# A change to a kernel

A Trainium2 kernel in raw Bass for eight cores. Each change is traced through the code before it is run; then its result is given, and at the end why.

## The inputs

From the reference program:

~~~python
kernel_name = 'mk_prb_d1_jaxref_1024_a71427'
def setup_inputs(seed: int = 0):
    np.random.seed(seed)
    _w = jnp.asarray
    def _L0_attn_setup():
        import jax, jax.numpy as jnp
        import numpy as np
        H = 1024
        NH = 16
        HD = H // NH
        key = jax.random.key(seed)
        ks = jax.random.split(key, 9)
        s = 0.02
        return {'hidden_states': jax.random.normal(ks[0], (2, 2048, H), dtype=jnp.float32), 'Wq': jax.random.normal(ks[1], (H, H), dtype=jnp.float32) * s, 'bq': jnp.zeros((H,), dtype=jnp.float32), 'Wk': jax.random.normal(ks[2], (H, H), dtype=jnp.float32) * s, 'bk': jnp.zeros((H,), dtype=jnp.float32), 'Wv': jax.random.normal(ks[3], (H, H), dtype=jnp.float32) * s, 'bv': jnp.zeros((H,), dtype=jnp.float32), 'Wo': jax.random.normal(ks[4], (H, H), dtype=jnp.float32) * s, 'bo': jnp.zeros((H,), dtype=jnp.float32)}
    _L0_attn_in = _L0_attn_setup()
    def _L0_ffn_setup():
        import jax, jax.numpy as jnp
        import numpy as np
        B, N, D = (4, 2048, 1024)
        SPARSITY = 0.01
        key = jax.random.key(seed)
        k1, k2, k3 = jax.random.split(key, 3)
        x = jax.random.normal(k1, (B, N, D), dtype=jnp.float32)
        spatial = jax.random.normal(k2, (D, D), dtype=jnp.float32) * 0.02
        freq = jnp.fft.fft(spatial, axis=-1)
        k = int(D * SPARSITY)
        mag = jnp.abs(freq)
        kth = jax.lax.top_k(mag, k)[0][:, -1:]
        w_sparse = jnp.where(mag >= kth, freq, 0.0 + 0j)
        bias = jax.random.normal(k3, (D,), dtype=jnp.float32) * 0.01
        return {'x': x, 'w_freq_real': jnp.real(w_sparse).astype(jnp.float32), 'w_freq_imag': jnp.imag(w_sparse).astype(jnp.float32), 'bias': bias}
    _L0_ffn_in = _L0_ffn_setup()
    _d = {
        "L0_attn_hidden_states": _L0_attn_in["hidden_states"],
        "L0_attn_Wq": _L0_attn_in["Wq"],
        "L0_attn_bq": _L0_attn_in["bq"],
        "L0_attn_Wk": _L0_attn_in["Wk"],
        "L0_attn_bk": _L0_attn_in["bk"],
        "L0_attn_Wv": _L0_attn_in["Wv"],
        "L0_attn_bv": _L0_attn_in["bv"],
        "L0_attn_Wo": _L0_attn_in["Wo"],
        "L0_attn_bo": _L0_attn_in["bo"],
        "L0_ffn_w_freq_real": _L0_ffn_in["w_freq_real"],
        "L0_ffn_w_freq_imag": _L0_ffn_in["w_freq_imag"],
        "L0_ffn_bias": _L0_ffn_in["bias"],
    }
    _x0 = _d["L0_attn_hidden_states"]
    _d["L0_attn_hidden_states"] = jax.random.normal(jax.random.fold_in(jax.random.key(seed), 1), (8, 4096, 1024), dtype=_x0.dtype)
    del _x0
    return _d
~~~

## The kernel

This version passes the check below. Parts that the changes do not touch are left out, as marked.

~~~python
import contextlib
import numpy as np
import concourse.bass as bass
import concourse.mybir as mybir
from concourse.bass_utils import run_bass_kernel_spmd
F32 = mybir.dt.float32
F16 = mybir.dt.float16
AF = mybir.ActivationFunctionType
ALU = mybir.AluOpType
T = 4096
D = 1024
NPAIR = 8
NG = 64
NST = 16
NSTEP = NG * NST
NTT = T // 128
NP = 5
LN64 = float(np.log(64.0))
SLOTS_A_PHASE = 6.7
SLOTS_FIRST = 7.4
FEW_ADDED = 14
NBIG = 24
BIG_FROM = 124
Z_SLOTS = 5.0
OVERDRAW = 2.7
ONE_PASS = 2
NROW = 192 - 8 * ONE_PASS
CHORE_A_PHASE = 1.2
NXH = 6
AHEAD = 4
NXT = 7
FIRST_F = 20
EARLY_Q = (56, 57, 58, 59)
def pair_of(g):
    return g // 8
def added(g):
    return FEW_ADDED if g < 16 else NST
def d1_kinds(cp):
    return [("D1", cp + 2 * c, a) for a in range(8) for c in range(2)]
def d2_kinds(r):
    return [("D2", r, b, pp) for b in range(2) for pp in range(2)]
class Plan:
    def __init__(self):
        self.jobs = []
        self.head = []
        self.slots = []
        self.done = []
        self.chores = []
        self.chore_ord = {}
        self.z_at = {}
        self.tail = []
        self.fil_ord = {}
        self.con_ord = {}
        self.key_ord = {}
        self.where = {}
        self.bank = {}
        self.before = {}
        self.holder = [None] * 7
        self._build()
    @staticmethod
    def n_slots(kind):
        return {"V": 16, "F": 9, "D1": 4, "D2": 8, "O1": 6, "O2": 2, "OF": 8}.get(kind[0], 8)
    def all_of(self, kind):
        return self.n_slots(kind) * self.cost(kind)
    @staticmethod
    def cost(kind):
        return 0.5 if kind[0] in ("V", "D2") else 1.0
    def _begin(self, kind, bank=0):
        self.jobs.append(kind)
        j = len(self.jobs) - 1
        self.where[kind] = j
        self.bank[j] = bank
        self.before[j] = self.holder[bank]
        self.holder[bank] = j
        return j
    def _end(self, j):
        if self.jobs[j][0] != "Z":
            self.fil_ord[j] = len(self.fil_ord)
        if self.jobs[j][0] == "K" and self.jobs[j][1] == 0:
            self.key_ord[j] = len(self.key_ord)
        else:
            self.con_ord[j] = len(self.con_ord)
    def _build(self):
# ... lines 84 to 95 left out
        todo = []
        dft = []
        for cp in range(2):
# ... lines 99 to 103 left out
        back = dft + [("V", 1, b) for b in range(16)]
# ... lines 105 to 108 left out
        first = []
        ended_at, chore_at = {}, {}
        now, at, credit, time = None, 0, 0.0, 0.0
        self.last_on_s2 = self.holder[1]
        def job_ready(kind, s):
            if kind[0] == "D1":
                cp = kind[1] % 2
                return chore_at.get(("U", cp, kind[2], 5 if cp else 3), s) < s - 2
            if kind[0] == "D2":
                return chore_at.get(("W", kind[1], 9), s) < s - 3
            if kind[0][0] == "O":
                need = [("Q", 56), ("Q", 57), ("V", 3, 15), ("K", 7, 1), ("F", 15)]
                return all(ended_at.get(k, s) < s - 10 for k in need)
            if kind[0] == "Q" and kind[1] in EARLY_Q:
                return ended_at.get(("V", 3, 15), s) < s
            return True
        def chore_ready(c, s):
            if c[0] == "U":
                if c[2] >= 2:
                    need = [("D1", c[1], c[2] - 2), ("D1", c[1] + 2, c[2] - 2)]
                else:
                    need = d1_kinds(0)[-4:] if c[1] else []
                n = 8 * c[1] + c[2]
                if n >= 9 and ended_at.get(("D2", 2, 1, 1), s) > s - 4:
                    return False
                if n >= 2 and chore_at.get(("U", *divmod(n - 2, 8), 1), s) > s - 4:
                    return False
            else:
                need = d1_kinds(c[1] % 2)
                if c[1] >= 2:
                    need = need + d2_kinds(c[1] - 2)
                elif c[1] == 1:
                    need = need + d2_kinds(2)
            return all(ended_at.get(k, s) < s for k in need)
        for s in range(NSTEP):
            g, d = divmod(s, NST)
            p, qs = divmod(g, 8)
            if d == 0:
                if g == 48:
                    first += [("K", 7, 0), ("K", 7, 1)] + [("Q", i) for i in EARLY_Q]
                    back += [("O1", i) for i in range(8 * ONE_PASS, 64)]
# ... lines 150 to 154 left out
                    first.append(("Q", g + 2))
                if p < 6 or (p == 6 and qs >= 2):
                    first.append(("K", p + 1, qs))
            if p == 7 and qs >= 1 and d == 4:
                back += [("OF" if qs - 1 < ONE_PASS else "O2", 8 * (qs - 1) + i) for i in range(8)]
            mine, here, ended = [], [], []
            if s >= NST and s % 2 == 0:
                a_phase = SLOTS_FIRST if s < 256 else SLOTS_A_PHASE
                credit = min(credit + a_phase, a_phase)
                time = min(time + CHORE_A_PHASE, 2.0)
            while todo and chore_ready(todo[0], s) and time > 0.0:
                c = todo.pop(0)
                time -= 0.7 if c[0] == "W" and c[2] < 6 else 0.42
                chore_at[c] = s
                self.chore_ord[c] = len(self.chore_ord)
                mine.append(c)
            if s >= NST and d == 2:
                assert now is None
                credit -= Z_SLOTS if g <= 16 else 2.5
                self.z_at[s] = self._begin(("Z", g - 1))
                self._end(self.z_at[s])
            elif s >= NST and (s % 2 == 0 or now is None and p == 7 and not first
                               and back and back[0][0] == "O2"):
                if now is None:
                    pick = next((q for q in (first, back) if q and job_ready(q[0], s)
                                 and (d or self.all_of(q[0]) <= credit + OVERDRAW)), None)
                    if pick is not None:
                        now, at = self._begin(pick.pop(0)), 0
                if now is not None:
                    kind = self.jobs[now]
                    n = self.n_slots(kind) - at
                    if d and n * self.cost(kind) > credit + OVERDRAW:
                        n = min(n, (self.n_slots(kind) + 1) // 2)
                    here = [(now, at + i) for i in range(n)]
                    credit -= n * self.cost(kind)
                    at += n
                    if at == self.n_slots(kind):
                        self._end(now)
                        ended.append(now)
                        ended_at[kind] = s
                        now = None
            self.chores.append(mine)
            self.slots.append(here)
            self.done.append(ended)
        assert not todo
        assert now is None or self.jobs[now][0][0] == "O"
        self.open_at_end = (now, at)
# ... lines 202 to 204 left out
        for kind in back:
# ... lines 206 to 215 left out
        self.ended_at = ended_at
# ... lines 217 to 221 left out
            for a, b in zip(parts, parts[1:]):
                assert self.row_of[(a, r)] + NXH <= self.row_of[(b, r)]
        for g in range(2, NG):
            assert ended_at[("Q", g)] < NST * g - 2
        for p in range(1, 8):
            assert ended_at[("K", p, 7)] < 8 * NST * p - 2
        for v in range(1, 4):
            for i in range(16):
                assert ended_at[("V", v, i)] < 16 * NST * v + i - 2
def build_nc():
    plan = Plan()
    jobs = plan.jobs
    nc = bass.Bass("TRN2", target_bir_lowering=False, dynamic_dma_scratch_size=8192)
    x_d = nc.dram_tensor("x", [T, D], F32, kind="ExternalInput").ap()
    wq_d = nc.dram_tensor("wq", [128, 8, 1024], F32, kind="ExternalInput").ap()
    wk_d = nc.dram_tensor("wk", [128, 8, 1024], F32, kind="ExternalInput").ap()
    wv_d = nc.dram_tensor("wv", [128, 4, 2048], F32, kind="ExternalInput").ap()
    wo_d = nc.dram_tensor("wo", [128, 8, 1024], F32, kind="ExternalInput").ap()
    bqk_d = nc.dram_tensor("bqkT", [128, 16], F32, kind="ExternalInput").ap()
    bo_d = nc.dram_tensor("bo_row", [1, D], F32, kind="ExternalInput").ap()
    fb_d = nc.dram_tensor("fb_row", [1, D], F32, kind="ExternalInput").ap()
    bv_d = nc.dram_tensor("bv_row", [4, 512], F32, kind="ExternalInput").ap()
    wr_d = nc.dram_tensor("wr", [128, 8, 1024], F32, kind="ExternalInput").ap()
    wi_d = nc.dram_tensor("wi", [128, 8, 1024], F32, kind="ExternalInput").ap()
    tw_d = nc.dram_tensor("twid", [128, 6144], F16, kind="ExternalInput").ap()
    ident_d = nc.dram_tensor("ident", [128, 128], F16, kind="ExternalInput").ap()
    eb_d = nc.dram_tensor("eb", [128, 128], F16, kind="ExternalInput").ap()
    one_d = nc.dram_tensor("ones", [128, 64], F16, kind="ExternalInput").ap()
    out_d = nc.dram_tensor("out", [T, D], F32, kind="ExternalOutput").ap()
    part_d = nc.dram_tensor("part_scr", [64, 128, 512], F32, kind="Internal").ap()
    def sb(name, cols, dt=F16):
        return nc.alloc_sbuf_tensor(name, [128, cols], dt).ap()
    XNT = sb("xnt", 8 * T)
    SL = sb("slots", 9 * 4096)
    KB = sb("kbuf", 2 * 4096)
    QB = sb("qbuf", 3 * 512)
    PB = sb("pbuf", NP * 2048)
    PSB = sb("psum_p", 2 * 2048)
    WKB = sb("wkb", 2 * 1024)
    WQB = sb("wqb", 2 * 1024)
    WVB = sb("wvb", 2048)
    XH = sb("xh", NXH * 512, F32)
    RT = sb("rt", 512, F32)
    POS = sb("po_copy", 512, F32)
    R16 = sb("r16", 16, F32)
    BVB = sb("bvb", 512)
    BZ = sb("bz", 1024)
    EB = sb("ebt", 128)
    ID = sb("identt", 128)
    ONE = sb("onest", 64)
    BQK = sb("bqkt", 16, F32)
    ST = sb("st", 2 * 12, F32)
    MV = sb("mv", 8 * 2, F32)
    LNV = sb("lnv", 8, F32)
    RSTD = sb("rstd", 8, F32)
    NMR = sb("nmr", 8, F32)
    EPSB = sb("epsb", 1, F32)
    def slot(i):
        return SL[:, i * 4096:(i + 1) * 4096]
    def ot(p):
        return slot(8 if p == 0 else p - 1)
    def pbuf(s):
        return PB[:, (s % NP) * 2048:(s % NP + 1) * 2048]
    def psb(g):
        return PSB[:, (g % 2) * 2048:(g % 2 + 1) * 2048]
    def qbuf(g):
        if g == 63:
            return WVB[:, 0:512]
        if g in EARLY_Q:
            return WVB[:, (g - EARLY_Q[0]) * 512:(g - EARLY_Q[0] + 1) * 512]
        return QB[:, (g % 3) * 512:(g % 3 + 1) * 512]
    def kbuf(p):
        return KB[:, (p % 2) * 4096:(p % 2 + 1) * 4096]
    def row_at(n):
        if n < BIG_FROM:
            return n % NXH, n // NXH
        return NXH + (n - BIG_FROM) % NBIG, (n - BIG_FROM) // NBIG
# ... lines 299 to 304 left out
    def xh(n):
        return XH[:, (n % NXH) * 512:(n % NXH + 1) * 512]
    MM = SL[:, 6 * 4096:8 * 4096]
    GB = SL[:, 2 * 4096:4 * 4096]
    TMP = SL[:, 4 * 4096:4 * 4096 + 2048]
    TW = SL[:, 4 * 4096 + 2048:6 * 4096]
    WB = [WVB, TMP]
    xh16 = XH.bitcast(F16)
    EO = [xh16[:, i * 512:(i + 1) * 512] for i in range(2)]
    UB = xh16[:, 1024:3072]
    x_a = SL[:, 2 * 4096:5 * 4096 + 2048].bitcast(F32)
    XT = [x_a[:, i * 1024:(i + 1) * 1024] for i in range(NXT)]
    XN = [SL[:, 5 * 4096 + 2048 + i * 1024:5 * 4096 + 3072 + i * 1024] for i in range(2)]
    def ub(c, a):
        return UB[:, ((a % 2) * 2 + c) * 512:((a % 2) * 2 + c + 1) * 512]
    def tw(r, cc):
        return TW[:, (2 * r + cc) * 768:(2 * r + cc + 1) * 768]
    def gq(c, q):
        return GB[:, c * 4096 + q * 1024:c * 4096 + (q + 1) * 1024]
    def vq(c, rho):
        return {0: gq(c, 0), 1: TMP[:, 0:1024], 2: gq(c, 1), 3: TMP[:, 1024:2048]}[rho]
    def part(ap, m):
        return ap.rearrange("p (c m k) -> p m c k", c=2, m=2)[:, m]
    ps = [nc.alloc_psum_tensor(f"pS{i}", [128, 1024], F32).ap() for i in range(3)]
    po = nc.alloc_psum_tensor("pO", [128, 512], F32).ap()
    pf = [nc.alloc_psum_tensor("pF", [128, 512], F32).ap(),
          ps[2][:, 512:1024], ps[2][:, 0:512], ps[0][:, 0:512], ps[0][:, 512:1024],
          ps[1][:, 0:512], ps[1][:, 512:1024]]
    ptr = ps[2][:, 0:512].bitcast(F16)
    def sbuf_of(u):
        return u % 2 if u < 2 * NST else (u - 2 * NST + 2) % 3
    def last_user(u):
        return next(w for w in range(u - 1, -1, -1) if sbuf_of(w) == sbuf_of(u))
    with contextlib.ExitStack() as stack:
        def sem(name):
            return stack.enter_context(nc.semaphore(name))
# ... lines 341 to 346 left out
        s_wv = sem("wv_in")
# ... lines 348 to 362 left out
        s_sc = sem("scores")
        s_ex = sem("exps")
        s_pv = sem("pv")
        s_add = sem("adds")
        s_z = sem("sums")
        s_nrm = sem("norm")
        s_poc = sem("po_copied")
        s_fil = sem("filler")
        s_con2 = sem("consumed")
        blk = stack.enter_context(nc.Block())
        def wait_normed(eng, t):
            if t % 2:
                eng.wait_ge(s_xo, t // 2 + 1)
            else:
                eng.wait_ge(s_xn, t // 2 + 1)
        def wait_consumed(eng, j):
            if j in plan.key_ord:
                eng.wait_ge(s_key, plan.key_ord[j] + 1)
            else:
                eng.wait_ge(s_con2, plan.con_ord[j] + 1)
        def adds_at(s):
            g, d = divmod(s, NST)
            return sum(added(i) - 1 for i in range(g)) + min(max(d, 1), added(g) - 1)
        @blk.tensor
        def _(te):
            def transposes(t):
                wait_normed(te, t)
                if t >= 1:
                    te.wait_ge(s_xt, t)
                for j in range(8):
                    at = 512 * (j % 2) + j // 2
                    last = te.transpose(ptr[:, j * 128:(j + 1) * 128],
                                        XN[t % 2][:, at:at + 509:4], ID)
                last.then_inc(s_tp, 1)
# ... lines 397 to 467 left out
            def scores(u):
                g, kc = divmod(u, 32)
                p = pair_of(g)
                if kc == 0:
                    te.wait_ge(s_con2, plan.con_ord[plan.where[("Q", g)]] + 1)
                    if g % 8 == 0 and g > 0:
                        te.wait_ge(s_con2, plan.con_ord[plan.where[("K", p, 7)]] + 1)
                if g == 0 and kc % 4 == 0:
                    wait_consumed(te, plan.where[("K", 0, kc // 4)])
                if u == 2 * NST:
                    te.wait_ge(s_xt, NTT)
                    wait_consumed(te, plan.last_on_s2)
                elif u >= 2:
                    te.wait_ge(s_ex, last_user(u) + 1)
                k, q, b = kbuf(p), qbuf(g), ps[sbuf_of(u)]
                te.matmul(b[:, 0:512], k[0:64, kc * 128:(kc + 1) * 128], q[0:64, :],
                          start=True, stop=True)
                te.matmul(b[:, 512:1024], k[64:128, kc * 128:(kc + 1) * 128], q[64:128, :],
                          start=True, stop=True, tile_position=(64, 0)).then_inc(s_sc, 1)
            def values(u):
                g, kc = divmod(u, 32)
                p = pair_of(g)
                te.wait_ge(s_ex, u + 1)
                if kc == 0 and g >= 1:
                    te.wait_ge(s_poc, g)
                if g % 16 == 0 and kc % 2 == 0:
                    te.wait_ge(s_con2, plan.con_ord[plan.where[("V", p // 2, kc // 2)]] + 1)
                v, b = slot(p)[:, kc * 128:(kc + 1) * 128], po
                e = pbuf(u // 2)[:, (u % 2) * 1024:(u % 2 + 1) * 1024]
                te.matmul(b[0:64, :], v[:, 0:64], e[:, 0:512], start=(kc == 0), stop=(kc == 31),
                          skip_group_check=True)
                mm = te.matmul(b[64:128, :], v[:, 64:128], e[:, 512:1024], start=(kc == 0),
                               stop=(kc == 31), tile_position=(0, 64), skip_group_check=True)
                if u % 2 == 1:
                    mm.then_inc(s_pv, 1)
            def sums(j):
                g = jobs[j][1]
                b = pf[plan.bank[j]]
                wait_consumed(te, plan.before[j])
                te.wait_ge(s_add, adds_at(NST * g + NST - 1))
                te.wait_ge(s_ex, 2 * NST * (g + 1))
                parts = [psb(g)] + [pbuf(NST * g + d) for d in range(added(g), NST)]
                last = 2 * len(parts) - 1
                for n in range(2 * len(parts)):
                    e = parts[n // 2][:, (n % 2) * 1024:(n % 2 + 1) * 1024]
                    te.matmul(b[0:64, :], ONE, e[:, 0:512], start=(n == 0), stop=(n == last),
                              skip_group_check=True)
                    mm = te.matmul(b[64:128, :], ONE, e[:, 512:1024], start=(n == 0),
                                   stop=(n == last), tile_position=(0, 64), skip_group_check=True)
                mm.then_inc(s_z, 1)
            def step(s):
                scores(2 * s)
                scores(2 * s + 1)
                if s % 2:
                    for u in range(2 * s - 6, 2 * s - 2):
                        values(u)
                elif s in plan.z_at:
                    sums(plan.z_at[s])
                for j, i in plan.slots[s]:
                    filler(j, i)
            te.wait_ge(s_id, 16)
            for t in range(NTT):
                transposes(t)
# ... lines 531 to 558 left out
            for i in range(16):
                filler(vb, i)
            scores(31)
            for s in range(NST, NSTEP):
                step(s)
            now, at = plan.open_at_end
            for j in plan.tail:
                for i in range(at if j == now else 0, plan.n_slots(jobs[j])):
                    filler(j, i)
            for u in range(2 * NSTEP - 4, 2 * NSTEP):
                values(u)
            sums(plan.z_last)
            for j in plan.last:
# ... lines 572 to 574 left out
        def _(sc):
            sc.dma_start(out=ID, in_=ident_d).then_inc(s_id, 16)
            sc.dma_start(out=EB, in_=eb_d).then_inc(s_con, 16)
            sc.dma_start(out=ONE, in_=one_d).then_inc(s_con, 16)
            sc.dma_start(out=BQK, in_=bqk_d).then_inc(s_con, 16)
            def rstd(t):
                c = t % 8
                sc.wait_ge(s_st, 3 * (t + 2))
                sc.activation(LNV[:, c:c + 2], MV[:, 2 * c + 1:2 * c + 4:2], AF.Ln,
                              bias=EPSB).then_inc(s_rs, 1)
                sc.wait_ge(s_rs, t + 1)
                if t >= 8:
                    wait_normed(sc, t - 8)
                    wait_normed(sc, t - 7)
                sc.activation(RSTD[:, c:c + 2], LNV[:, c:c + 2], AF.Exp,
                              scale=-0.5).then_inc(s_rs, 1)
            def normed(t):
                c = t % 8
                sc.wait_ge(s_nm, t // 2 + 1)
                if t >= 2:
                    sc.wait_ge(s_tp, t - 1)
                sc.activation(XN[t % 2], XT[t % NXT], AF.Identity, bias=NMR[:, c:c + 1],
                              scale=RSTD[:, c:c + 1]).then_inc(s_xo, 1)
            def first_keys(b):
                j = plan.where[("K", 0, b)]
                if b == 0:
                    sc.wait_ge(s_con, 3 * 16)
                sc.wait_ge(s_fil, plan.fil_ord[j] + 1)
                sc.activation(kbuf(0)[:, b * 512:(b + 1) * 512], pf[plan.bank[j]], AF.Identity,
                              bias=BQK[:, 8:9]).then_inc(s_key, 1)
            def exps(u):
                s = u // 2
                if u % 2 == 0 and s >= NP:
                    sc.wait_ge(s_pv, s - NP + 1)
                    if (s - NP) % NST < added((s - NP) // NST):
                        sc.wait_ge(s_add, adds_at(s - NP))
                    else:
                        sc.wait_ge(s_z, (s - NP) // NST + 1)
                sc.wait_ge(s_sc, u + 1)
                sc.activation(pbuf(s)[:, (u % 2) * 1024:(u % 2 + 1) * 1024], ps[sbuf_of(u)], AF.Exp,
                              bias=-LN64, scale=0.125).then_inc(s_ex, 1)
            sc.wait_ge(s_ms, 2)
            rstd(0)
            for t in range(NTT + 4):
                if t >= 5 and t % 4 == 1:
                    first_keys(t // 4 - 1)
                if t % 2 == 0 and t < NTT:
                    normed(t + 1)
                if t < NTT:
                    sc.wait_ge(s_tp, t + 1)
                    sc.activation(XNT.rearrange("p (j t) -> p j t", j=8)[:, :, t * 128:(t + 1) * 128],
                                  ptr.rearrange("p (j t) -> p j t", j=8),
                                  AF.Copy).then_inc(s_xt, 1)
                if t >= 6:
                    exps(t - 6)
                if t % 2 == 0 and t + 2 < NTT:
                    rstd(t + 2)
            for u in range(30, 2 * NSTEP):
                exps(u)
        @blk.vector
        def _(v):
            v.memset(BZ, 0.0).then_inc(s_ms, 1)
            v.memset(EPSB, 1e-5).then_inc(s_ms, 1)
            def stats(t):
                x, c = XT[t % NXT], t % 8
                v.wait_ge(s_x[t % NXT], (t // NXT + 1) * 16)
                o = ST[:, (t % 2) * 12:(t % 2 + 1) * 12]
                v.bn_stats(o[:, 0:6], x[:, 0:512]).then_inc(s_st, 1)
                v.bn_stats(o[:, 6:12], x[:, 512:1024]).then_inc(s_st, 1)
                v.wait_ge(s_st, 3 * t + 2)
                if t >= 8:
                    wait_normed(v, t - 8)
                v.bn_aggr(MV[:, 2 * c:2 * c + 2], o).then_inc(s_st, 1)
            def consume(j):
                kind, b = jobs[j], pf[plan.bank[j]]
                v.wait_ge(s_fil, plan.fil_ord[j] + 1)
                if kind[0] == "K":
                    p, tb = kind[1:]
                    op = v.tensor_scalar(kbuf(p)[:, tb * 512:(tb + 1) * 512], b,
                                         BQK[:, 8 + p:9 + p], None, ALU.add)
                elif kind[0] == "Q":
                    p = kind[1] // 8
                    op = v.tensor_scalar(qbuf(kind[1]), b, BQK[:, p:p + 1], None, ALU.add)
                elif kind[0] == "V":
                    g2, tt = kind[1:]
                    dst = SL[:, 2 * g2 * 4096:(2 * g2 + 2) * 4096].rearrange(
                        "p (r k c) -> p k r c", r=2, k=32)[:, 2 * tt:2 * tt + 2]
                    op = v.tensor_tensor(dst, b.rearrange("p (k r c) -> p k r c", k=2, r=2),
                                         BVB.rearrange("p (k r c) -> p k r c", k=2, r=2), ALU.add)
                elif kind[0] == "D1":
                    r, a = kind[1:]
                    q, cc = divmod(a, 2)
                    op = v.tensor_copy(gq(r // 2, q)[:, cc * 512:(cc + 1) * 512], b)
                elif kind[0] == "D2":
                    r, nb, pp = kind[1:]
                    jm = 2 * r + nb
                    dst = MM[:, jm * 1024:(jm + 1) * 1024].rearrange(
                        "p (k r) -> p r k", r=4)[:, 2 * pp:2 * pp + 2]
                    op = v.tensor_scalar_mul(dst, b.rearrange("p (r k) -> p r k", r=2), 1.0 / D)
                else:
                    n = plan.row_of[kind]
                    b_at, use = row_at(n)
                    v.wait_ge(s_hl[b_at], (use + 1) * 16)
                    op = v.tensor_tensor(row_buf(n), b, row_buf(n), ALU.add)
                op.then_inc(s_con2, 1)
            def chore(c):
                n = plan.chore_ord[c]
                if n >= 1:
                    v.wait_ge(s_dft, n)
                if c[0] == "U":
                    cp, a, i = c[1:]
                    n = 8 * cp + a
                    ws = WB[n % 2].rearrange("p (m q c) -> p m q c", m=2, q=4)
                    if i == 0:
                        v.wait_ge(s_w[n % 2], 32 * (n // 2 + 1))
                    if i < 2:
                        if i == 0 and (cp or a >= 2):
                            prev = ("D1", cp + 2, a - 2) if a >= 2 else ("D1", 2, 6 + a)
                            v.wait_ge(s_fil, plan.fil_ord[plan.where[prev]] + 1)
                        op = v.tensor_tensor(EO[i].rearrange("p (m c) -> p m c", m=2),
                                             ws[:, :, i], ws[:, :, i + 2],
                                             ALU.subtract if cp else ALU.add)
                    elif cp == 0:
                        op = v.tensor_tensor(ub(i - 2, a), EO[0], EO[1],
                                             ALU.subtract if i == 3 else ALU.add)
                    else:
                        k, m = divmod(i - 2, 2)
                        op = v.tensor_tensor(ub(k, a)[:, m * 256:(m + 1) * 256],
                                             EO[0][:, m * 256:(m + 1) * 256],
                                             EO[1][:, (1 - m) * 256:(2 - m) * 256],
                                             ALU.add if k == m else ALU.subtract)
                else:
                    r, i = c[1:]
                    k = r // 2
                    t0, t1 = TMP[:, 0:1024], TMP[:, 1024:2048]
                    if i == 0 and r:
                        prev = ("D2", {2: 0, 1: 2, 3: 1}[r], 1, 1)
                        v.wait_ge(s_fil, plan.fil_ord[plan.where[prev]] + 1)
                    if i == 0:
                        v.wait_ge(s_con2, plan.con_ord[plan.where[("D1", r % 2 + 2, 7)]] + 1)
                    if i < 4:
                        lo, hi = gq(k, i // 2), gq(k, i // 2 + 2)
                        op = v.tensor_tensor(hi if i % 2 else (t1 if i else t0), lo, hi,
                                             ALU.subtract if i % 2 else ALU.add)
                    elif i < 6:
                        op = v.tensor_tensor(gq(k, i - 4), t0, t1,
                                             ALU.subtract if i == 5 else ALU.add)
                    else:
                        w, m = divmod(i - 6, 2)
                        op = v.tensor_tensor(part((t1 if w else t0), m), part(gq(k, 2), m),
                                             part(gq(k, 3), 1 - m),
                                             ALU.add if w == m else ALU.subtract)
                op.then_inc(s_dft, 1)
            def norm(j):
                g = jobs[j][1]
                p, qs = divmod(g, 8)
                v.wait_ge(s_z, g + 1)
                v.transpose(RT, pf[plan.bank[j]]).then_inc(s_con2, 1)
                v.wait_ge(s_con2, plan.con_ord[j] + 1)
                v.reciprocal(R16, RT[:, 0:512:32]).then_inc(s_nrm, 1)
                v.wait_ge(s_nrm, 3 * g + 1)
                v.transpose(RT.rearrange("p (b c) -> p b c", c=32),
                            R16.unsqueeze(2).to_broadcast([128, 16, 32])).then_inc(s_nrm, 1)
                v.wait_ge(s_nrm, 3 * g + 2)
                if g < NG - 1:
                    v.wait_ge(s_poc, g + 1)
                else:
                    v.wait_ge(s_pv, NSTEP)
                v.tensor_tensor(ot(p)[:, qs * 512:(qs + 1) * 512], POS if g < NG - 1 else po, RT,
                                ALU.mult).then_inc(s_nrm, 1)
            def copy_po(g):
                v.wait_ge(s_pv, NST * (g + 1))
                if g >= 1:
                    v.wait_ge(s_nrm, 3 * g)
                v.tensor_copy(POS, po).then_inc(s_poc, 1)
            def add(s):
                g, d = divmod(s, NST)
                if d == 1:
                    v.wait_ge(s_ex, 2 * s + 2)
                    if g >= 2:
                        v.wait_ge(s_z, g - 1)
                    v.tensor_tensor(psb(g), pbuf(s - 1), pbuf(s), ALU.add).then_inc(s_add, 1)
                elif 1 < d < added(g):
                    v.wait_ge(s_ex, 2 * s + 2)
                    v.wait_ge(s_add, adds_at(s) - 1)
                    v.tensor_tensor(psb(g), psb(g), pbuf(s), ALU.add).then_inc(s_add, 1)
            def normed(t):
                c = t % 8
                v.wait_ge(s_rs, t + 2)
                if t >= 2:
                    v.wait_ge(s_tp, t - 1)
                v.tensor_scalar(XN[t % 2], XT[t % NXT], MV[:, 2 * c:2 * c + 1], RSTD[:, c:c + 1],
                                ALU.subtract, ALU.mult).then_inc(s_xn, 1)
# ... lines 768 to 779 left out
            for t in range(NTT + 5):
# ... lines 781 to 783 left out
                if t == 5:
                    v.wait_ge(s_con, 3 * 16)
                    v.wait_ge(s_wv, 48)
                if 5 <= t:
                    for j in plan.head[t - 5]:
# ... lines 789 to 791 left out
                    stats(t + 3)
                if t >= 8 and t % 2 == 0:
                    add((t - 8) // 2)
            for s in range(15, NSTEP):
                for j in plan.done[s]:
                    if jobs[j][0] == "V" and jobs[j][2] == 0:
                        v.wait_ge(s_wv, (jobs[j][1] + 1) * 48)
                    consume(j)
                if s % NST == 1:
                    copy_po(s // NST - 1)
                if s in plan.z_at:
                    norm(plan.z_at[s])
                add(s)
                for c in plan.chores[s]:
                    chore(c)
            for j in plan.tail:
                consume(j)
            norm(plan.z_last)
# ... lines 810 to 820 left out
            def tile(d, r):
                return d[(r // 2) * 128:(r // 2 + 1) * 128, (r % 2) * 512:(r % 2 + 1) * 512]
# ... lines 823 to 843 left out
                sp.dma_start(out=tile(out_d, r) if kind in ("O2", "OF") else part_d[r],
                             in_=row_buf(n)).then_inc(s_hs[row_at(n)[0]], 16)
# ... lines 846 to 849 left out
            def fil(kind):
                return plan.fil_ord[plan.where[kind]] + 1
# ... lines 852 to 864 left out
            def load_wk(p):
                if p >= 2:
                    gp.wait_ge(s_fil, fil(("K", p - 2, 7)))
                gp.dma_start(out=WKB[:, (p % 2) * 1024:(p % 2 + 1) * 1024],
                             in_=wk_d[:, p, :]).then_inc(s_wk[p % 2], 16)
# ... lines 870 to 929 left out
    def by_column(w, n):
        return np.ascontiguousarray(
            np.asarray(w, f).T[feature].reshape(8, 128, n, D // n).transpose(1, 2, 0, 3).reshape(128, n, 8 * D // n))
# ... lines 933 to 960 left out
~~~

## The check

Each version is built for the chip and then run in the instruction-level simulator with its race detector on. The run must end, and the outputs must be finite and agree with the reference within bounds. A version can fail by a data race, a semaphore race, a deadlock, NaN or inf, wrong values, a read of memory that it has not written, or a refusal by the build. The simulator fills memory that was never written with NaN and refuses most reads of bytes that still belong to an earlier tile.

## Change 1, to the kernel above

~~~diff
--- before.py
+++ after.py
@@ -14,20 +14,23 @@
 NST = 16
 NSTEP = NG * NST
 NTT = T // 128
-NP = 5
+NP = 6
+HEAD_TILES = 32
+NPER = (2 * NSTEP - HEAD_TILES) // 3
 LN64 = float(np.log(64.0))
-SLOTS_A_PHASE = 6.7
-SLOTS_FIRST = 7.4
+SLOTS_FIRST = 4.6
+SLOTS_A_PERIOD = 4.7
+PHASE = 8.0
 FEW_ADDED = 14
 NBIG = 24
 BIG_FROM = 124
-Z_SLOTS = 5.0
+Z_SLOTS = 2.0
 OVERDRAW = 2.7
 ONE_PASS = 2
 NROW = 192 - 8 * ONE_PASS
-CHORE_A_PHASE = 1.2
-NXH = 6
-AHEAD = 4
+CHORE_A_PERIOD = 1.0
+NXH = 4
+AHEAD = 2
 NXT = 7
 FIRST_F = 20
 EARLY_Q = (56, 57, 58, 59)
@@ -35,6 +38,15 @@
     return g // 8
 def added(g):
     return FEW_ADDED if g < 16 else NST
+def unit_of(u):
+    return (u - HEAD_TILES) // 3
+def exps_to(u):
+    if u < HEAD_TILES:
+        return u + 1
+    k, i = divmod(u - HEAD_TILES, 3)
+    return HEAD_TILES + 2 * k + (2 if i == 2 else 1)
+def issued_in(u):
+    return unit_of(u) if (u - HEAD_TILES) % 3 == 2 else unit_of(u) - 1
 def d1_kinds(cp):
     return [("D1", cp + 2 * c, a) for a in range(8) for c in range(2)]
 def d2_kinds(r):
@@ -43,9 +55,10 @@
     def __init__(self):
         self.jobs = []
         self.head = []
-        self.slots = []
-        self.done = []
-        self.chores = []
+        self.phases = {}
+        self.done = {}
+        self.chores = {}
+        self.valued = {}
         self.chore_ord = {}
         self.z_at = {}
         self.tail = []
@@ -113,12 +126,12 @@
         def job_ready(kind, s):
             if kind[0] == "D1":
                 cp = kind[1] % 2
-                return chore_at.get(("U", cp, kind[2], 5 if cp else 3), s) < s - 2
+                return chore_at.get(("U", cp, kind[2], 5 if cp else 3), s) < s - 1
             if kind[0] == "D2":
-                return chore_at.get(("W", kind[1], 9), s) < s - 3
+                return chore_at.get(("W", kind[1], 9), s) < s - 2
             if kind[0][0] == "O":
                 need = [("Q", 56), ("Q", 57), ("V", 3, 15), ("K", 7, 1), ("F", 15)]
-                return all(ended_at.get(k, s) < s - 10 for k in need)
+                return all(ended_at.get(k, s) < s - 7 for k in need)
             if kind[0] == "Q" and kind[1] in EARLY_Q:
                 return ended_at.get(("V", 3, 15), s) < s
             return True
@@ -129,9 +142,9 @@
                 else:
                     need = d1_kinds(0)[-4:] if c[1] else []
                 n = 8 * c[1] + c[2]
-                if n >= 9 and ended_at.get(("D2", 2, 1, 1), s) > s - 4:
+                if n >= 9 and ended_at.get(("D2", 2, 1, 1), s) > s - 3:
                     return False
-                if n >= 2 and chore_at.get(("U", *divmod(n - 2, 8), 1), s) > s - 4:
+                if n >= 2 and chore_at.get(("U", *divmod(n - 2, 8), 1), s) > s - 3:
                     return False
             else:
                 need = d1_kinds(c[1] % 2)
@@ -140,10 +153,18 @@
                 elif c[1] == 1:
                     need = need + d2_kinds(2)
             return all(ended_at.get(k, s) < s for k in need)
-        for s in range(NSTEP):
-            g, d = divmod(s, NST)
-            p, qs = divmod(g, 8)
-            if d == 0:
+        def pick_from(k):
+            for q in (first, back):
+                if q and job_ready(q[0], k) and self.all_of(q[0]) <= credit + OVERDRAW:
+                    return q
+            return None
+        group, zg, done_v, o2_from = -1, 0, 27, {}
+        for k in range(-1, NPER):
+            c = HEAD_TILES + 3 * k
+            while group < min(c + 3, 2 * NSTEP - 1) // 32:
+                group += 1
+                g = group
+                p, qs = divmod(g, 8)
                 if g == 48:
                     first += [("K", 7, 0), ("K", 7, 1)] + [("Q", i) for i in EARLY_Q]
                     back += [("O1", i) for i in range(8 * ONE_PASS, 64)]
@@ -155,47 +176,81 @@
                     first.append(("Q", g + 2))
                 if p < 6 or (p == 6 and qs >= 2):
                     first.append(("K", p + 1, qs))
-            if p == 7 and qs >= 1 and d == 4:
-                back += [("OF" if qs - 1 < ONE_PASS else "O2", 8 * (qs - 1) + i) for i in range(8)]
-            mine, here, ended = [], [], []
-            if s >= NST and s % 2 == 0:
-                a_phase = SLOTS_FIRST if s < 256 else SLOTS_A_PHASE
-                credit = min(credit + a_phase, a_phase)
-                time = min(time + CHORE_A_PHASE, 2.0)
-            while todo and chore_ready(todo[0], s) and time > 0.0:
-                c = todo.pop(0)
-                time -= 0.7 if c[0] == "W" and c[2] < 6 else 0.42
-                chore_at[c] = s
-                self.chore_ord[c] = len(self.chore_ord)
-                mine.append(c)
-            if s >= NST and d == 2:
-                assert now is None
-                credit -= Z_SLOTS if g <= 16 else 2.5
-                self.z_at[s] = self._begin(("Z", g - 1))
-                self._end(self.z_at[s])
-            elif s >= NST and (s % 2 == 0 or now is None and p == 7 and not first
-                               and back and back[0][0] == "O2"):
-                if now is None:
-                    pick = next((q for q in (first, back) if q and job_ready(q[0], s)
-                                 and (d or self.all_of(q[0]) <= credit + OVERDRAW)), None)
-                    if pick is not None:
-                        now, at = self._begin(pick.pop(0)), 0
-                if now is not None:
-                    kind = self.jobs[now]
-                    n = self.n_slots(kind) - at
-                    if d and n * self.cost(kind) > credit + OVERDRAW:
-                        n = min(n, (self.n_slots(kind) + 1) // 2)
-                    here = [(now, at + i) for i in range(n)]
-                    credit -= n * self.cost(kind)
-                    at += n
-                    if at == self.n_slots(kind):
-                        self._end(now)
-                        ended.append(now)
-                        ended_at[kind] = s
-                        now = None
-            self.chores.append(mine)
-            self.slots.append(here)
-            self.done.append(ended)
+            if k in o2_from:
+                q = o2_from[k] - 56
+                back += [("OF" if q < ONE_PASS else "O2", 8 * q + i) for i in range(8)]
+            rate = SLOTS_FIRST if c < 512 else SLOTS_A_PERIOD
+            credit = min(credit + rate, PHASE)
+            time = min(time + CHORE_A_PERIOD, 2.5)
+            mine, items, ended = [], [], []
+            while todo and chore_ready(todo[0], k) and time > 0.0:
+                e = todo.pop(0)
+                time -= 0.7 if e[0] == "W" and e[2] < 6 else 0.42
+                chore_at[e] = k
+                self.chore_ord[e] = len(self.chore_ord)
+                mine.append(e)
+            left = PHASE
+            need = max(0, c - 4 - done_v)
+            z_lag = 0 if added(zg) < NST else 2
+            z_due = zg < NG - 1 and 32 * zg + 31 <= c + 1 - z_lag
+            in_use = False
+            if now is None and not z_due:
+                q = pick_from(k)
+                if q is not None and (self.all_of(q[0]) <= left - need or need == 0):
+                    now, at = self._begin(q.pop(0)), 0
+            if now is not None:
+                kind = self.jobs[now]
+                n = self.n_slots(kind) - at
+                items += [("f", now, at + i) for i in range(n)]
+                credit -= n * self.cost(kind)
+                left -= n * self.cost(kind)
+                self._end(now)
+                ended.append(now)
+                ended_at[kind] = k
+                now, in_use = None, True
+            n = c + 2 - done_v
+            if n < 4 and not in_use:
+                n = c + 1 - done_v
+            n = min(n, max(need, int(left)), 31 - done_v % 32 if done_v % 32 < 31 else 32)
+            if n >= 2 or need:
+                for u in range(done_v + 1, done_v + 1 + n):
+                    items.append(("v", u))
+                    self.valued[u] = k
+                done_v += n
+                left -= n
+            if z_due and not in_use and done_v >= 32 * zg + 31:
+                j = self._begin(("Z", zg))
+                self._end(j)
+                self.z_at[k] = j
+                items.append(("z", j))
+                credit -= Z_SLOTS
+                left -= 2 + 2 * (NST - added(zg))
+                if zg >= 56:
+                    o2_from[k + 2] = zg
+                zg += 1
+            elif not in_use and left >= 2:
+                q = pick_from(k)
+                if q is not None:
+                    kind = q[0]
+                    cost = self.all_of(kind)
+                    if cost <= left + 0.01 or left >= 3.9:
+                        q.pop(0)
+                        j = self._begin(kind)
+                        n = self.n_slots(kind)
+                        if cost > left + 0.01:
+                            n = (n + 1) // 2
+                        items += [("f", j, i) for i in range(n)]
+                        credit -= n * self.cost(kind)
+                        if n == self.n_slots(kind):
+                            self._end(j)
+                            ended.append(j)
+                            ended_at[kind] = k
+                        else:
+                            now, at = j, n
+            self.chores[k] = mine
+            self.phases[k] = items
+            self.done[k] = ended
+        self.first_left = done_v + 1
         assert not todo
         assert now is None or self.jobs[now][0][0] == "O"
         self.open_at_end = (now, at)
@@ -222,12 +277,12 @@
             for a, b in zip(parts, parts[1:]):
                 assert self.row_of[(a, r)] + NXH <= self.row_of[(b, r)]
         for g in range(2, NG):
-            assert ended_at[("Q", g)] < NST * g - 2
+            assert ended_at[("Q", g)] < issued_in(32 * g) - 1
         for p in range(1, 8):
-            assert ended_at[("K", p, 7)] < 8 * NST * p - 2
+            assert ended_at[("K", p, 7)] < issued_in(256 * p) - 1
         for v in range(1, 4):
             for i in range(16):
-                assert ended_at[("V", v, i)] < 16 * NST * v + i - 2
+                assert ended_at[("V", v, i)] < self.valued[512 * v + 2 * i]
 def build_nc():
     plan = Plan()
     jobs = plan.jobs
@@ -281,7 +336,10 @@
     def ot(p):
         return slot(8 if p == 0 else p - 1)
     def pbuf(s):
-        return PB[:, (s % NP) * 2048:(s % NP + 1) * 2048]
+        return weights(2 * s, 2)
+    def weights(u, n):
+        at = (u + 4) % (2 * NP) * 1024
+        return PB[:, at:at + n * 1024]
     def psb(g):
         return PSB[:, (g % 2) * 2048:(g % 2 + 1) * 2048]
     def qbuf(g):
@@ -325,16 +383,16 @@
         return {0: gq(c, 0), 1: TMP[:, 0:1024], 2: gq(c, 1), 3: TMP[:, 1024:2048]}[rho]
     def part(ap, m):
         return ap.rearrange("p (c m k) -> p m c k", c=2, m=2)[:, m]
-    ps = [nc.alloc_psum_tensor(f"pS{i}", [128, 1024], F32).ap() for i in range(3)]
+    ps_two = nc.alloc_psum_tensor("pS01", [128, 2048], F32).ap()
+    ps_one = nc.alloc_psum_tensor("pS2", [128, 1024], F32).ap()
+    ps = [ps_two[:, 0:1024], ps_two[:, 1024:2048], ps_one]
     po = nc.alloc_psum_tensor("pO", [128, 512], F32).ap()
     pf = [nc.alloc_psum_tensor("pF", [128, 512], F32).ap(),
           ps[2][:, 512:1024], ps[2][:, 0:512], ps[0][:, 0:512], ps[0][:, 512:1024],
           ps[1][:, 0:512], ps[1][:, 512:1024]]
     ptr = ps[2][:, 0:512].bitcast(F16)
     def sbuf_of(u):
-        return u % 2 if u < 2 * NST else (u - 2 * NST + 2) % 3
-    def last_user(u):
-        return next(w for w in range(u - 1, -1, -1) if sbuf_of(w) == sbuf_of(u))
+        return u % 2 if u < HEAD_TILES else (u - HEAD_TILES) % 3
     with contextlib.ExitStack() as stack:
         def sem(name):
             return stack.enter_context(nc.semaphore(name))
@@ -474,11 +532,13 @@
                         te.wait_ge(s_con2, plan.con_ord[plan.where[("K", p, 7)]] + 1)
                 if g == 0 and kc % 4 == 0:
                     wait_consumed(te, plan.where[("K", 0, kc // 4)])
-                if u == 2 * NST:
+                if u == HEAD_TILES + 2:
                     te.wait_ge(s_xt, NTT)
                     wait_consumed(te, plan.last_on_s2)
+                elif u > HEAD_TILES + 1:
+                    te.wait_ge(s_ex, exps_to(u - 3))
                 elif u >= 2:
-                    te.wait_ge(s_ex, last_user(u) + 1)
+                    te.wait_ge(s_ex, exps_to(u - 2))
                 k, q, b = kbuf(p), qbuf(g), ps[sbuf_of(u)]
                 te.matmul(b[:, 0:512], k[0:64, kc * 128:(kc + 1) * 128], q[0:64, :],
                           start=True, stop=True)
@@ -487,7 +547,7 @@
             def values(u):
                 g, kc = divmod(u, 32)
                 p = pair_of(g)
-                te.wait_ge(s_ex, u + 1)
+                te.wait_ge(s_ex, exps_to(u))
                 if kc == 0 and g >= 1:
                     te.wait_ge(s_poc, g)
                 if g % 16 == 0 and kc % 2 == 0:
@@ -505,7 +565,7 @@
                 b = pf[plan.bank[j]]
                 wait_consumed(te, plan.before[j])
                 te.wait_ge(s_add, adds_at(NST * g + NST - 1))
-                te.wait_ge(s_ex, 2 * NST * (g + 1))
+                te.wait_ge(s_ex, exps_to(32 * g + 31))
                 parts = [psb(g)] + [pbuf(NST * g + d) for d in range(added(g), NST)]
                 last = 2 * len(parts) - 1
                 for n in range(2 * len(parts)):
@@ -515,16 +575,14 @@
                     mm = te.matmul(b[64:128, :], ONE, e[:, 512:1024], start=(n == 0),
                                    stop=(n == last), tile_position=(0, 64), skip_group_check=True)
                 mm.then_inc(s_z, 1)
-            def step(s):
-                scores(2 * s)
-                scores(2 * s + 1)
-                if s % 2:
-                    for u in range(2 * s - 6, 2 * s - 2):
-                        values(u)
-                elif s in plan.z_at:
-                    sums(plan.z_at[s])
-                for j, i in plan.slots[s]:
-                    filler(j, i)
+            def phase(k):
+                for item in plan.phases[k]:
+                    if item[0] == "v":
+                        values(item[1])
+                    elif item[0] == "z":
+                        sums(item[1])
+                    else:
+                        filler(item[1], item[2])
             te.wait_ge(s_id, 16)
             for t in range(NTT):
                 transposes(t)
@@ -559,13 +617,19 @@
             for i in range(16):
                 filler(vb, i)
             scores(31)
-            for s in range(NST, NSTEP):
-                step(s)
+            for k in range(-1, NPER):
+                c = HEAD_TILES + 3 * k
+                if k >= 0:
+                    scores(c + 2)
+                if k + 1 < NPER:
+                    scores(c + 3)
+                    scores(c + 4)
+                phase(k)
             now, at = plan.open_at_end
             for j in plan.tail:
                 for i in range(at if j == now else 0, plan.n_slots(jobs[j])):
                     filler(j, i)
-            for u in range(2 * NSTEP - 4, 2 * NSTEP):
+            for u in range(plan.first_left, 2 * NSTEP):
                 values(u)
             sums(plan.z_last)
             for j in plan.last:
@@ -602,16 +666,25 @@
                 sc.wait_ge(s_fil, plan.fil_ord[j] + 1)
                 sc.activation(kbuf(0)[:, b * 512:(b + 1) * 512], pf[plan.bank[j]], AF.Identity,
                               bias=BQK[:, 8:9]).then_inc(s_key, 1)
-            def exps(u):
-                s = u // 2
-                if u % 2 == 0 and s >= NP:
+            def wait_weights_free(s):
+                if s >= NP:
                     sc.wait_ge(s_pv, s - NP + 1)
                     if (s - NP) % NST < added((s - NP) // NST):
                         sc.wait_ge(s_add, adds_at(s - NP))
                     else:
                         sc.wait_ge(s_z, (s - NP) // NST + 1)
+            def exps(u):
+                if u % 2 == 0:
+                    wait_weights_free(u // 2)
                 sc.wait_ge(s_sc, u + 1)
-                sc.activation(pbuf(s)[:, (u % 2) * 1024:(u % 2 + 1) * 1024], ps[sbuf_of(u)], AF.Exp,
+                sc.activation(weights(u, 1), ps[sbuf_of(u)], AF.Exp,
+                              bias=-LN64, scale=0.125).then_inc(s_ex, 1)
+            def exps_two(u):
+                wait_weights_free(u // 2)
+                if u % 2:
+                    wait_weights_free(u // 2 + 1)
+                sc.wait_ge(s_sc, u + 2)
+                sc.activation(weights(u, 2), ps_two, AF.Exp,
                               bias=-LN64, scale=0.125).then_inc(s_ex, 1)
             sc.wait_ge(s_ms, 2)
             rstd(0)
@@ -629,8 +702,11 @@
                     exps(t - 6)
                 if t % 2 == 0 and t + 2 < NTT:
                     rstd(t + 2)
-            for u in range(30, 2 * NSTEP):
+            for u in range(30, HEAD_TILES):
                 exps(u)
+            for k in range(NPER):
+                exps_two(HEAD_TILES + 3 * k)
+                exps(HEAD_TILES + 3 * k + 2)
         @blk.vector
         def _(v):
             v.memset(BZ, 0.0).then_inc(s_ms, 1)
@@ -750,12 +826,12 @@
             def add(s):
                 g, d = divmod(s, NST)
                 if d == 1:
-                    v.wait_ge(s_ex, 2 * s + 2)
+                    v.wait_ge(s_ex, exps_to(2 * s + 1))
                     if g >= 2:
                         v.wait_ge(s_z, g - 1)
                     v.tensor_tensor(psb(g), pbuf(s - 1), pbuf(s), ALU.add).then_inc(s_add, 1)
                 elif 1 < d < added(g):
-                    v.wait_ge(s_ex, 2 * s + 2)
+                    v.wait_ge(s_ex, exps_to(2 * s + 1))
                     v.wait_ge(s_add, adds_at(s) - 1)
                     v.tensor_tensor(psb(g), psb(g), pbuf(s), ALU.add).then_inc(s_add, 1)
             def normed(t):
@@ -792,18 +868,23 @@
                     stats(t + 3)
                 if t >= 8 and t % 2 == 0:
                     add((t - 8) // 2)
-            for s in range(15, NSTEP):
-                for j in plan.done[s]:
-                    if jobs[j][0] == "V" and jobs[j][2] == 0:
-                        v.wait_ge(s_wv, (jobs[j][1] + 1) * 48)
-                    consume(j)
-                if s % NST == 1:
-                    copy_po(s // NST - 1)
-                if s in plan.z_at:
-                    norm(plan.z_at[s])
-                add(s)
-                for c in plan.chores[s]:
-                    chore(c)
+            for k in range(-1, NPER):
+                c = HEAD_TILES + 3 * k
+                for u in range(c, c + 3):
+                    if u % 2 and u > 29:
+                        add(u // 2)
+                for e in plan.chores[k]:
+                    chore(e)
+                for item in plan.phases[k]:
+                    if item[0] == "v" and item[1] % 32 == 31 and item[1] < 2 * NSTEP - 1:
+                        copy_po(item[1] // 32)
+                    elif item[0] == "z":
+                        norm(item[1])
+                    elif item[0] == "f" and item[2] == plan.n_slots(jobs[item[1]]) - 1:
+                        j = item[1]
+                        if jobs[j][0] == "V" and jobs[j][2] == 0:
+                            v.wait_ge(s_wv, (jobs[j][1] + 1) * 48)
+                        consume(j)
             for j in plan.tail:
                 consume(j)
             norm(plan.z_last)
~~~

### Trace

1. The diff, hunk by hunk.
- Constants: `NP` 5→6 (PB), `NXH` 6→4 (XH), `AHEAD` 4→2, new `HEAD_TILES=32`, `NPER=(2048-32)//3=672`, new slot rates.
- Helpers `unit_of`, `exps_to` (an s_ex value), `issued_in`.
- Plan: `phases`, `done`, `chores` become dicts keyed by period k; `valued` is new; readiness margins shrink; the step loop becomes a period loop emitting "f", "v" and "z" items; three assertions are restated.
- `pbuf` goes through `weights(u,n)`, rotated by 4 tiles.
- PSUM: `pS01` (2048 columns) and `pS2` replace three tensors; `sbuf_of` changes.
- PE: scores, values and sums wait on s_ex through `exps_to`; `phase(k)` replaces `step(s)`.
- ScalarE: `exps_two` joins two tiles in one activation.
- VectorE: add waits through `exps_to`; the main loop runs add, chores, then items.

2. Space. PB grows 2048 fp16 columns, 4096 B per partition. XH shrinks by 2·512 fp32 columns, 4096 B. Net growth is zero. `UB = xh16[:, 1024:3072]` needs 3072 fp16 columns; XH now holds 4096. PSUM is 4+2+1+1 = 8 banks. Both sums fit.

3. Can `weights(u,2)` run past PB? For u=32+3k, (u+4)%12 = (36+3k)%12 is 0, 3, 6 or 9, so the pair ends by tile 10 of 0..11. For `pbuf(s)`, 2s+4 is even, so it ends by 11. Head and main loop share the map. No wrap.

4. Is the wide activation legal? It reads [128,2048] fp32 over four PSUM banks and writes fp16 to SBUF. The Trainium skill's advanced details state that one instruction may read several PSUM banks, and its ScalarE page allows 4K free elements from PSUM. Each matmul still writes one 512-column bank. Legal.

5. s_ex counts. The head gives 32: the t loop reaches u=29, then `range(30, HEAD_TILES)`. Period k adds two. `exps_to(32)=exps_to(33)=33`, `exps_to(34)=34`, `exps_to(35)=35`. Last: u=2047, k=671, i=2 gives 32+1342+2=1376 = 32+2·672. Exact.

6. Score buffers. u=32 uses ps[0] and waits `exps_to(30)`=31; u=33 uses ps[1] and waits 32, the reads of tiles 30 and 31. u=34 is the first on ps[2], which held `ptr` and head jobs: it waits `s_xt` 32 and `last_on_s2`. u=35 and 36 wait 33, the first exps_two; u=37 waits `exps_to(34)`=34. At the end, k=671 issues only scores(2047), waiting `exps_to(2044)`=1374. Every overwrite follows its read. Main-loop fillers use the default bank 0, pF, so none lands under a score.

7. Weights reuse: does each overwrite of PB wait? For an even u, exps_two touches pair u//2 only. For odd u=35 it touches 35 and 36: `wait_weights_free(17)` and `(18)`. The odd last tile, u=37, has no wait of its own, but pair 18 was waited for by exps_two(35). Pair s replaces s-6, matching `s % 6`; s_pv ≥ s-5 covers the value reads, and s_add or s_z the others. Closed.

8. The new Vector order: is add called once per s? k=-1 has c=29 and u>29, giving add(15) after the head's add(0..14). k=0 gives add(16) from u=33; k=1 gives add(17) and add(18) from 35 and 37; k=671 has u=2045..2047, giving 1022 and 1023. `adds_at` therefore still equals the running count.

9. Values and po. The head did 0..27; k=-1 has n=31-27=4, so 28..31, and Vector runs copy_po(0). k=0: c=32, n=3, below 4, becomes 2: values 32 and 33, waiting s_poc 1, then sums(0). The term `31 - done_v % 32` stops a phase at a group end, so copy_po always falls between two groups. A "z" needs `done_v >= 32 * zg + 31`, so copy_po(g) precedes norm(g) on Vector, and norm(g-1) precedes copy_po(g). `first_left` covers the remainder through 2047.

10. Can s_z lock the loop for g<16? Tiles 32g+28..31 are freed only by sums(g), and pair 16g+20, tile 32g+40, waits for it. Z is first due at c=32g+30..32, again three and six later, the third at c≤32g+38. Before phase k, PE needs exps through c+1≤32g+39, below the blocked pair; c=32g+38 is even, so its exps_two does not wait for the next pair.
Can Z slip past three periods? A carried filler sets in_use in one period; an unfinished done_v may let one split job start, costing one more. If done_v is 30 in group at c=33, n=1 and need=0 skips it; at c=36 need=2 forces it. The third period always takes Z. Vector's preceding adds there reach u≤32g+39. No cycle.

11. For g≥16, z_lag=2 makes sums(g) start at c≥32g+32, so add(16g+15) belongs to an earlier Vector period. psb(g) is rewritten at group g+2, after s_z≥g+1. Adds in period k need exps to c+2, whose scores PE issues at the start of k, before the phase that needs Vector. The last value that exps(c+2) needs is c-9 or earlier, from a previous phase. Closed.

12. kbuf and qbuf overwrites. K(p+1) and Q(g+2) enter when c+3 reaches the new group; the old pair's last scores are ≤c+2, issued before phase k. TensorE matmuls complete in program order per the Trainium skill, so s_fil covers those reads. At k=-1 the while loop handles groups 0 and 1.

13. Consumer order. Only the last slot of a split job triggers consume; `_end` runs in item order, so fil_ord and con_ord match the queues. One pF job at a time is open: a carried one gets all its remaining slots and is ended before the Z test, and `in_use` then keeps Z out of that period. Chores now precede consumes, but need `ended_at < s`, a strictly earlier period. Their waits on s_fil, s_con2, s_w and s_dft remain.

14. V tiles: `ended_at < valued[512v+2i]` puts the consume in an earlier period, and values waits s_con2 anyway. Q and K assertions use `issued_in`, matching where scores(u) is issued. Whether every assertion holds depends partly on left-out job lists.

15. Rows: `row_at` and `xh` follow NXH=4. The load and store waits and `row_buf` are left out, so AHEAD=2 with four buffers cannot be followed further. `o2_from` covers q=0..6 from Z 56..62, as before; Z 62 falls due at c≥2016, well before c=2045.

16. Weighing: no fault emerges. The riskiest new access is the two-tile write of exps_two at odd u, closed by `wait_weights_free(u // 2 + 1)`. What remains is the schedule assertions and the row loads in left-out lines. The forecast is a pass.

Verdict before the run: it passes the check (chance of passing: 77 in 100).

### Result

The version passed the check. It also gave the right result on a Trainium2 chip.

## Why change 1 passed

A near version deadlocked:

~~~text
DeadlockException: Deadlock detected!
simulate(): machine quiescent with 5 timeline(s) still parked — deadlock:
  Core 0: DVE waits for an instruction of its own.
  Core 0: DVE is stuck at I-24416 (EventSemaphore, just before kernel.py:819): po_copied (Sem191) is 8 and must be >= 9. DVE I-24437 (TensorCopy, kernel.py:825) would add 1, but comes 21 instructions after this wait, on the same engine; 54 more instructions would add to it.
[cut]
~~~

From that version to this one:

~~~diff
--- before.py
+++ after.py
@@ -219,5 +219,5 @@
                 done_v += n
                 left -= n
-            if z_due and not in_use:
+            if z_due and not in_use and done_v >= 32 * zg + 31:
                 j = self._begin(("Z", zg))
                 self._end(j)
~~~

The most fragile point is the order in which VectorE meets `copy_po(g)` and `norm(g)`. The loop walks `plan.phases[k]`: a "v" item with `item[1] % 32 == 31` emits `copy_po`, and a "z" item emits `norm`. `norm(g)` holds VectorE at `v.wait_ge(s_poc, g + 1)`, and only `copy_po` increments `s_poc`, on the same engine.

`z_due` follows the period start `c`, while the value matmuls follow `done_v`, which can lag. `if z_due and not in_use and done_v >= 32 * zg + 31:` therefore keeps the Z item back until tile 32g+31 is listed, so the copy comes first.

The near version lacks that third term. Its message fits group 8: `po_copied` is 8 and must be at least 9, and the TensorCopy that would add 1 comes 21 instructions after the wait on DVE. That is `copy_po(8)`, tied to tile 287, behind `norm(8)`. The one copy plus 54 more make 55, for groups 8 to 62; with the 8 done, 63.

The rule comes from the code and the message: an engine that runs in order cannot pass a wait whose increment stands later in its own stream. The Trainium skill's PSUM page also calls VectorE's queue strict FIFO.

The trace in hindsight. The forecast was right. Step 9 decided it: "A "z" needs `done_v >= 32 * zg + 31`, so copy_po(g) precedes norm(g) on Vector" is exactly the order that the near version broke.

Step 10's "The third period always takes Z" was asserted rather than derived: a carried job in the first period and a split job begun in the second would leave Z to a fourth. The clean run settles it for this plan.

Steps 14 and 15 left the schedule assertions and the row loads open because parts of `_build`, and `row_buf` with the load and store waits, are left out; the pass settles both for the simulator, and the chip run gave the right result too.

To carry over. When a change replaces a fixed step order with a generated item list that several engines walk, check for every item whose handler waits on a semaphore that the same engine increments that the generator cannot list the waiter before the incrementer, above all when the two are scheduled from different counters.
